# A change to a kernel

A Trainium2 kernel in raw Bass. Each change is traced through the code before it is run; then its result is given, and at the end why.

## The inputs

The reference program's inputs, by name, type and shape:

~~~text
L0_attn_x: float32 [4, 512, 256]
L0_attn_norm1_w: float32 [256]
L0_attn_wq: float32 [256, 128]
L0_attn_wk: float32 [256, 128]
L0_attn_wv: float32 [256, 256]
L0_attn_w_ig: float32 [256, 8]
L0_attn_b_ig: float32 [8]
L0_attn_w_fg: float32 [256, 8]
L0_attn_b_fg: float32 [8]
L0_attn_w_og: float32 [256, 256]
L0_attn_mh_w: float32 [256]
L0_attn_w_out: float32 [256, 256]
L0_attn_norm2_w: float32 [256]
L0_attn_w_gate: float32 [256, 1024]
L0_attn_w_up: float32 [256, 1024]
L0_attn_w_down: float32 [1024, 256]
L0_ffn_Wg: float32 [704, 256]
L0_ffn_Wu: float32 [704, 256]
L0_ffn_Wd: float32 [256, 704]
L0_ffn_Wr: float32 [8, 256]
L0_ffn_Ag: float32 [8, 16, 256]
L0_ffn_Bg: float32 [8, 704, 16]
L0_ffn_Au: float32 [8, 16, 256]
L0_ffn_Bu: float32 [8, 704, 16]
L0_ffn_Ad: float32 [8, 16, 704]
L0_ffn_Bd: float32 [8, 256, 16]
L1_attn_weight_qkv: float32 [768, 256]
L1_attn_weight_out: float32 [256, 256]
L1_ffn_w_gate: float32 [256, 1024]
L1_ffn_w_up: float32 [256, 1024]
L1_ffn_w_down: float32 [1024, 256]
~~~

## The kernel

This version passes the check below. Parts that the changes do not touch are left out, as marked.

~~~python
import concourse.bass as bass
from concourse import mybir
from contextlib import ExitStack
fp32 = mybir.dt.float32
fp32r = mybir.dt.float32r
ALU = mybir.AluOpType
ACT = mybir.ActivationFunctionType
AX = mybir.AxisListType
P = 128
B, S, D = 4, 512, 256
C = S // P
KD = D // P
F = 704
FB = -(-F // P)
# ... lines 15 to 19 left out
H = 8
# ... lines 21 to 23 left out
NF = FF // P
# ... lines 25 to 28 left out
    def __init__(self, sem, per, credit=0):
        self.sem, self.per, self.credit = sem, per, credit
    def at(self, turn, k):
        return turn * self.per + (k + self.credit)
class Steps:
    def __init__(self, sem, turn, per):
        self.sem, self.turn, self.per, self.n = sem, turn, per, 0
# ... lines 36 to 44 left out
class Map:
    def __init__(self, nc, at):
        self.nc, self.at = nc, at
    def __call__(self, name, shape, dt=fp32):
        n = 4
        for x in shape[1:]:
            n *= x
        t = self.nc.alloc_sbuf_tensor_at(name, shape, dt, offset=self.at)
        self.at += -(-n // 32) * 32
        assert self.at <= self.nc.sbuf_top, name
        return t
    def pair(self, name, shape):
        return self(name + "_hi", shape, fp32r), self(name + "_lo", shape, fp32r)
def f32(ap):
    return ap.bitcast(fp32)
# ... lines 60 to 77 left out
class Weights:
# ... lines 79 to 83 left out
    def split_high(self, act, first=0, end=None):
        for n in range(self.all)[first:end]:
# ... lines 86 to 89 left out
            self.nc.scalar.activation(p.hi, p.raw, ACT.Copy).then_inc(self.high, 1)
    def split_low(self, dve, first=0, end=None):
        for n in range(self.all)[first:end]:
            p = self.pieces[n]
            dve.wait_ge(self.high, n + 1)
            self.nc.vector.tensor_tensor(out=p.lo, in0=p.raw, in1=f32(p.hi), op=ALU.subtract).then_inc(self.low, 1)
# ... lines 96 to 100 left out
FFN_ROUTER, FFN_RANKS, FFN_GATE_UP, FFN_EXPAND, FFN_SQUEEZE, FFN_DOWN, FFN_BACK = KD * EW, KD * 2 * ER, KD * 2 * F, 2 * F + FT, FB * ER, FB * D, D
FFN_ALL = FFN_ROUTER + FFN_RANKS + FFN_GATE_UP + FFN_EXPAND + FFN_SQUEEZE + FFN_DOWN + FFN_BACK
# ... lines 103 to 109 stand in the diff
            return ctx.enter_context(nc.semaphore(name))
        def counted(name, per, credit=0):
            return Signal(sems(name), per, credit)
        psum = ctx.enter_context(nc.psum_tensor("bank", [P, 8, 512], fp32))
        g = Shared()
        keep = Map(nc, -(-nc.sbuf_base // KB) * KB)
        g.psum, g.bank = psum, [psum[:, n, :] for n in range(8)]
        g.sems, g.counted = sems, counted
        g.ident = keep("ident", [P, P])
        g.minus_half = keep("minus_half", [P, 16])
        g.expert_rank = keep("expert_rank", [P, C * E])
        g.cols = keep("cols", [P, 3, KD])
        g.norm1_col, g.norm2_col, g.mh_col = g.cols[:, 0, :], g.cols[:, 1, :], g.cols[:, 2, :]
        moment, g.roots = keep("moment", [P, B * C, 2]), keep("roots", [P, B, 2, C])
        g.moment, g.mean = moment, moment[:, :, 0]
        g.late_rstd, g.late_shift = keep("late_rstd", [P, B * C]), keep("late_shift", [P, B * C])
        g.y_sq, g.y_ms, g.y_rs = keep("y_sq", [P, C]), keep("y_ms", [P, C]), keep("y_rs", [P, C])
        res, xn = keep("res", [P, B * C, D]), keep("xn", [P, B * C, D])
        g.XN = keep.at - 4 * B * C * D
        g.res, g.xnf = res[:, :, :].rearrange("p t d -> p (t d)"), xn[:, :, :].rearrange("p t d -> p (t d)")
        g.W0 = -(-keep.at // KB) * KB
        g.LO = g.W0 + 4 * MLP_ALL
        g.F_HI = g.LO + 4 * FUSED_ALL
        g.FREE = g.F_HI + 4 * FFN_ALL
        fused_lo, g.fused_raw = Map(nc, g.LO)("fused_lo", [P, FUSED_ALL], fp32r), Map(nc, g.LO)("fused_raw", [P, FUSED_ALL])
        g.mlp_w = Map(nc, g.W0)("mlp_hi", [P, MLP_ALL], fp32r)[:, :], fused_lo[:, 0:MLP_ALL]
# ... lines 136 to 142 stand in the diff
        rest = fused_phase(nc, g, opening, l1)
        layer1_phase(nc, g, l1, rest, out)
def moments(nc, v, st, mean, var, t):
    nc.vector.tensor_tensor(out=t[0][:, :], in0=st[:, :, 1], in1=st[:, :, 4], op=ALU.add).then_inc(v.sem, v.one())
    nc.vector.tensor_tensor(out=t[1][:, :], in0=st[:, :, 1], in1=st[:, :, 4], op=ALU.subtract).then_inc(v.sem, v.one())
    nc.vector.tensor_tensor(out=t[2][:, :], in0=st[:, :, 2], in1=st[:, :, 5], op=ALU.add).then_inc(v.sem, v.one())
    nc.vector.wait_ge(v.sem, v.done())
    nc.vector.tensor_scalar(out=mean, in0=t[0][:, :], scalar1=0.5, scalar2=None, op0=ALU.mult).then_inc(v.sem, v.one())
# ... lines 151 to 154 left out
def mlstm_phase(nc, g, src, after, following):
    bank, ident = g.bank, g.ident
# ... lines 157 to 185 left out
    ys = [Map(nc, m.at)("m_ys0", [P, C, D]), Map(nc, m.at + 4 * H * P)("m_ys1", [P, C, D])]
# ... lines 187 to 189 left out
    eq = m("m_eq", [P, B, S - P])
    ends = m("m_ends", [P, B * C + C * R])
    gend, dec, dexp = ends[:, 0:B * C].rearrange("p (b c) -> p b c", b=B), m("m_dec", [P, B, C - 1]), m("m_dexp", [P, B, C - 1])
    state, part = m("m_state", [P, VW]), m("m_part", [P, VW])
# ... lines 194 to 199 stand in the diff
    gate_bias, gate_bias15 = m("gate_bias", [2 * R, 1]), m("gate_bias15", [2 * R, 1])
    st = m("m_st", [P, C, 6])
    vv, rr, shift = [m(f"m_vv{n}", [P, 2, C]) for n in range(2)], g.roots, m("m_shift", [P, B, C])
    raw_g = sq[:, 0:2, :].rearrange("p c d -> p (c d)")
    one, sg = g.sems, g.counted
# ... lines 205 to 214 left out
    const_ready, x_loaded, cols_loaded = one("m_const"), [one(f"m_x{n}") for n in range(B)], one("m_cols")
    NORM = 2 * C + 1
    norm_steps, vars_ready, rooted, shifted = one("m_norm"), sg("m_vars", 1), sg("m_rooted", 1), one("m_shifted")
    y_ready, yT_t, yT_hi, yT_lo, gated = [sg(f"m_y{n}", 1) for n in range(2)], sg("m_yTt", KD), sg("m_yThi", KD), sg("m_yTlo", KD), one("m_gated")
    act_rows, dve_rows, tables_t, act_tables, dve_tables = (one("m_" + n) for n in ("act_rows", "dve_rows", "tables_t", "act_tables", "dve_tables"))
# ... lines 220 to 226 stand in the diff
    k_t, q_t, kv_t, og_t = sg("m_k_t", 1), sg("m_q_t", 1), sg("m_kv_t", C), sg("m_og_t", 2)
    k_in, q_in, qt_in, kv_in, og_in = sg("m_k_in", 1), sg("m_q_in", 2), sg("m_qt", 1), sg("m_kv_in", 2 * C), sg("m_og_in", 2)
    masked, weight, ktil_ready = sg("m_masked", C), sg("m_weight", C), sg("m_ktil", 1)
    scores, PT_ready, intra, local = sg("m_scores", C), sg("m_PT", C), sg("m_intra", C), sg("m_local", C - 1)
    part_ready, state_ready, evicted = sg("m_part", C - 2), sg("m_state", C - 1), sg("m_evicted", 2 * C)
    ms_steps, powed, tot_read, h_ready, xn_ready = sg("m_ms", 10), sg("m_pow", 2), sg("m_tot_read", 2), sg("m_h", 2), sg("m_xn", C)
    ABS_N, SUM_SQ, MAX_N, SQ_N, MEAN = range(1, 6)
    hT_t, hT_hi, hT_lo, out_t, added = sg("m_hTt", 2), sg("m_hThi", 2 * KD), sg("m_hTlo", 2 * KD), sg("m_out_t", 2), sg("m_added", 2)
    score_banks = g.psum[:, 0:4, 0:2 * P]
    gate_bank, n_bank, local_bank = bank[4], bank[4], bank[5]
# ... lines 237 to 242 stand in the diff
    og_bank = lambda b, n: (bank[7], bank[6])[n] if b == 0 else bank[6]
    hT_bank = lambda b, f: (bank[7], bank[5], bank[6])[f] if b == B - 1 else bank[7]
    out_bank = lambda b, f: (bank[7], bank[4], bank[7])[f] if b == B - 1 else (bank[7], bank[6])[f]
    chunks_of = lambda b, f: (0, 2) if f == 0 else (2, 2) if b < B - 1 else (f + 1, 1)
    turned_h = lambda b, f: cut(hT[min(f, 1)], a, a, slice(0, 2 * P) if f == 0 or b < B - 1 else chunk(f - 1))
    per_head = lambda ap: ap.rearrange("p (h e) -> p h e", e=V1)
    chunk = lambda c: slice(c * P, (c + 1) * P)
# ... lines 250 to 255 left out
    with block:
        @block.sync
        def _(sp):
            for b in range(B):
                sp.dma_start(g.res[:, b * C * D:(b + 1) * C * D].rearrange("p (c d) -> p c d", d=D), g.x_in[:, tiles(b), :]).then_inc(x_loaded[b], 16)
            def spread_rows(n):
                b, c = divmod(n, C)
                if n >= RING:
                    sp.wait_ge(intra.sem, n - RING + 1)
                rows = scratch[of(b), chunk(c)].unsqueeze(0).to_broadcast([P, H, P])
                sp.dma_start(W[n % RING][:, :, :], rows).then_inc(loaded[n % RING], 16)
            sp.wait_ge(dve_rows, G_ROW)
            sp.dma_start(scratch, row[5][0:R, :]).then_inc(stored, 16)
            sp.wait_ge(stored, 16)
            sp.wait_ge(gated, 1)
            for n in range(RING):
                spread_rows(n)
            sp.wait_ge(tables_t, SPREAD_T + B - 1)
            sp.wait_ge(og_t.sem, og_t.at(0, 2))
            after.issue(sp, 0)
            for n in range(RING, N):
                spread_rows(n)
# ... lines 278 to 285 stand in the diff
                pe.wait_ge(y_ready[b % 2].sem, y_ready[b % 2].at(b // 2, 1))
                if b >= 2:
                    pe.wait_ge(yT_lo.sem, yT_lo.at(b - 2, KD))
                for k in range(KD):
                    for c in range(C):
                        last = nc.tensor.transpose(turn_banks[b % 2][k][:, chunk(c)], ys[b % 2][:, c, k * P:(k + 1) * P], ident[:, :])
                    last.then_inc(yT_t.sem, 1)
# ... lines 293 to 344 left out
            def turn_gates():
                pe.wait_ge(dve_rows, M_ROW)
                pe.wait_ge(act_rows, G_COPIED)
                for c in range(C):
                    last = nc.tensor.transpose(tg_bank[:, c * P:c * P + 3 * R], gr[:, chunk(c)], ident[0:3 * R, 0:3 * R])
                last.then_inc(tables_t, 1)
                pe.wait_ge(dve_rows, DIAG)
                nc.tensor.matmul(small_bank[:, ends_cols], ones_row[0:R, 0:P], diag[:, :, :].rearrange("r c n -> r (c n)"),
                                 start=True, stop=True)
                for b in range(B):
                    last = nc.tensor.matmul(small_bank[:, b * C:(b + 1) * C], head_spread[:, b, :], ends_of(row[5][0:R, :]), start=True, stop=True)
                last.then_inc(tables_t, 1)
                for b in range(B):
                    if b == 2:
                        project_k(1)
                        pe.wait_ge(act_tables, TG_IN)
                    elif b == 3:
                        pe.wait_ge(act_tables, ENDS_IN)
                    nc.tensor.matmul(spread_banks[b][:, 0:S - P], head_spread[:, b, :], qrow[:, :], start=True, stop=True).then_inc(tables_t, 1)
            def score(n):
                b, c = divmod(n, C)
                if n:
                    pe.wait_ge(PT_ready.sem, n)
# ... lines 368 to 458 left out
            project_q(1)
# ... lines 460 to 465 stand in the diff
                    project_k(b + 1)
# ... lines 467 to 513 left out
        def _(act):
            act.dma_start(g.cols[:, :, :], g.cols_in).then_inc(cols_loaded, 16)
            act.dma_start(gate_bias[:, :], g.bias_in).then_inc(cols_loaded, 16)
            fetch.issue(act, 0)
            act.wait_ge(x_loaded[0], 16)
            fetch.issue(act, 1)
            fetch.issue(act, 2)
            def turn_scale(b):
                act.wait_ge(shifted, b // 2 + 1)
                if b >= 2:
                    act.wait_ge(yT_t.sem, yT_t.at(b - 2, KD))
# ... lines 525 to 527 left out
            def high_y(b):
                for k in range(KD):
                    act.wait_ge(yT_t.sem, yT_t.at(b, k + 1))
                    nc.scalar.activation(yT[b][0][:, k, :], turn_banks[b % 2][k][:, :], ACT.Copy, scale=g.norm1_col[:, k:k + 1]).then_inc(yT_hi.sem, 1)
            def copy_k(b):
                act.wait_ge(k_t.sem, k_t.at(b, 1))
                nc.scalar.activation(kT[b % 2][:, :], k_bank[:, :], ACT.Copy).then_inc(k_in.sem, 1)
            def copy_q(b):
                act.wait_ge(q_t.sem, q_t.at(b, 1))
                for n in range(2):
                    nc.scalar.activation(q2[b % 2][:, n, :], q_bank(b)[:, :], ACT.Copy, scale=odd_even[:, n:n + 1]).then_inc(q_in.sem, 1)
            def copy_kv(b, c):
# ... lines 540 to 542 left out
                nc.scalar.activation(ktok[:, c, :], kv_bank(b, c)[:, Kc], ACT.Copy).then_inc(kv_in.sem, 1)
                nc.scalar.activation(per_head(v1[b % 2][:, c, :])[:, :, 0:DV], kv_bank(b, c)[:, P:NKV].rearrange("p (h e) -> p h e", e=DV),
                                     ACT.Copy).then_inc(kv_in.sem, 1)
# ... lines 546 to 559 left out
            def evict(b, c):
# ... lines 561 to 563 left out
                nc.scalar.activation(tot[:, c, :], n_bank[:, 0:VW], ACT.Copy).then_inc(evicted.sem, 1)
                nc.scalar.activation(sq[:, c, :].rearrange("p (h d) -> p h d", d=DV), per_head(n_bank[:, 0:VW])[:, :, 0:DV], ACT.Square).then_inc(evicted.sem, 1)
            def high_h(b, f):
                act.wait_ge(hT_t.sem, hT_t.at(b, f + 1))
                if b:
                    act.wait_ge(out_t.sem, out_t.at(b - 1, min(f, 1) + 1))
# ... lines 570 to 575 stand in the diff
            high_y(0)
            high_y(1)
# ... lines 578 to 597 left out
            nc.scalar.activation(gr[R:2 * R, :], row[5][0:R, :], ACT.Copy).then_inc(act_rows, 1)
# ... lines 599 to 601 left out
            act.wait_ge(tables_t, TG_T)
            nc.scalar.activation(tg[:, :, :], tg_bank[:, :].rearrange("p (c s) -> p c s", c=C)[:, :, 0:3 * R], ACT.Copy).then_inc(act_tables, 1)
            act.wait_ge(tables_t, ENDS_T)
            nc.scalar.activation(ends[:, :], small_bank[:, 0:B * C + C * R], ACT.Copy).then_inc(act_tables, 1)
            act.wait_ge(act_tables, TG_IN)
            nc.scalar.activation(ea[:, 1, :, :], tg[:, :, 2 * R:3 * R], ACT.Exp).then_inc(act_tables, 1)
            def decay_of_queries(b):
                act.wait_ge(tables_t, SPREAD_T + b)
                nc.scalar.activation(eq[:, b, :], spread_banks[b][:, 0:S - P], ACT.Exp, scale=-1.0).then_inc(eq_ready.sem, 1)
            act.wait_ge(dve_tables, DEC)
            nc.scalar.activation(dexp[:, :, :], dec[:, :, :], ACT.Exp).then_inc(act_tables, 1)
            decay_of_queries(0)
            decay_of_queries(1)
            act.wait_ge(dve_tables, GA)
            nc.scalar.activation(ea[:, 0, :, :], ga[:, :, :], ACT.Exp).then_inc(act_tables, 1)
            decay_of_queries(2)
            decay_of_queries(3)
            weights(0)
            copy_k(1)
            weights(1)
            copy_q(1)
            for b in range(B - 1):
# ... lines 624 to 639 left out
                evict(b, 2)
                high_h(b, 0)
# ... lines 642 to 647 stand in the diff
            weights(N - 1)
            evict(b, 1)
# ... lines 650 to 660 left out
        def _(pool):
            CONST = Steps(const_ready, 0, 0)
            def roots(b):
                pool.wait_ge(vars_ready.sem, vars_ready.at(b, 1))
                nc.gpsimd.tensor_tensor(out=rr[:, b, :, :].rearrange("p n c -> p (n c)"), in0=vv[b % 2][:, :, :].rearrange("p n c -> p (n c)"),
                                        in1=g.minus_half[:, 0:2 * C], op=ALU.pow).then_inc(rooted.sem, 1)
            def scale_x(b):
                pool.wait_ge(rooted.sem, rooted.at(b, 1))
                if b >= 2:
                    pool.wait_ge(yT_t.sem, yT_t.at(b - 2, KD))
                for c in range(C):
                    last = nc.gpsimd.tensor_scalar(out=ys[b % 2][:, c, :], in0=x_of(b, c), scalar1=g.mean[:, b * C + c:b * C + c + 1],
                                                   scalar2=rr[:, b, 1, c:c + 1], op0=ALU.subtract, op1=ALU.mult)
                last.then_inc(y_ready[b % 2].sem, 1)
# ... lines 675 to 695 left out
            nc.gpsimd.memset(ident[:, :], 0.0).then_inc(CONST.sem, CONST.one())
# ... lines 697 to 736 left out
            pool.wait_ge(act_tables, EA_K)
# ... lines 738 to 758 left out
        def _(dve):
            by_pair = lambda t: t[:, :, :].rearrange("p (r n) s -> p r (n s)", n=2)
            def statistics(b):
                w = Steps(norm_steps, b, NORM)
                dve.wait_ge(x_loaded[b], 16)
# ... lines 764 to 769 left out
                if b >= 2:
                    dve.wait_ge(rooted.sem, rooted.at(b - 2, 1))
# ... lines 772 to 968 left out
class Hidden:
# ... lines 970 to 972 left out
        self.gate_up = gate_up
# ... lines 974 to 988 left out
    def act_silu(self, act, i, u, gate):
        r = slice(0, self.rows(u))
        act.wait_ge(self.gate_up.sem, self.gate_up.at(i, u + 1))
        act.wait_ge(self.hidden.sem, self.hidden.at(i, u - 1))
        self.nc.scalar.activation(self.s[u % 2][r, :], gate[r, :], ACT.Silu).then_inc(self.silu.sem, 1)
    def act_hi(self, act, i, u):
        act.wait_ge(self.hidden.sem, self.hidden.at(i, u + 1))
        self.nc.scalar.activation(self.unit(i, u)[0], self.product(i, u), ACT.Copy).then_inc(self.hi.sem, 1)
# ... lines 997 to 1001 left out
    def dve_lo(self, dve, i, u):
        hi, lo = self.unit(i, u)
        dve.wait_ge(self.hi.sem, self.hi.at(i, u + 1))
        self.nc.vector.tensor_tensor(out=lo, in0=self.product(i, u), in1=f32(hi), op=ALU.subtract).then_inc(self.lo.sem, 1)
class Opening:
    def __init__(self, nc, g, fetch):
        self.nc, self.g, self.fetch = nc, g, fetch
        at = [0]
        for n in (FFN_ROUTER, FFN_RANKS, FFN_GATE_UP, FFN_EXPAND, FFN_SQUEEZE, FFN_DOWN, FFN_BACK):
            at.append(at[-1] + n)
        self.at = at
# ... lines 1013 to 1040 left out
        self.ys, self.junk = spare("f_ys0", [P, C, D]), Map(nc, spare.at + 4 * KD * S)("f_junk0", [P, D])
        sg = g.counted
        self.squared, self.ms_ready, self.powed, self.y_ready = sg("f_sq", C), sg("f_ms", 1), sg("f_pow", 1), sg("f_y", C)
        self.yT_t, self.yT_hi, self.yT_lo = sg("f_yTt", KD), sg("f_yThi", KD), sg("f_yTlo", KD)
        self.bank = lambda k: g.bank[2 + k]
        self.gate_up = sg("h_gate_up", units)
        self.pgu = [t[:, 0:MLP_GATE_UP].rearrange("p (u k n f) -> p u k n f", u=NF, k=KD, n=2) for t in g.mlp_w]
    def gates(self, pe, u):
# ... lines 1049 to 1053 left out
        last.then_inc(self.gate_up.sem, 1)
    def turn_y(self, pe):
        pe.wait_ge(self.y_ready.sem, self.y_ready.at(0, C))
        for k in range(KD):
            for c in range(C):
                last = self.nc.tensor.transpose(self.bank(k)[:, c * P:(c + 1) * P], self.ys[:, c, k * P:(k + 1) * P], self.g.ident[:, :])
            last.then_inc(self.yT_t.sem, 1)
# ... lines 1061 to 1065 left out
    def high_y(self, act):
        for k in range(KD):
            act.wait_ge(self.yT_t.sem, self.yT_t.at(0, k + 1))
            self.nc.scalar.activation(self.yT[0][:, k, :], self.bank(k)[:, :], ACT.Copy, scale=self.g.norm2_col[:, k:k + 1]).then_inc(self.yT_hi.sem, 1)
# ... lines 1070 to 1080 left out
    def low_y(self, dve):
        for k in range(KD):
            dve.wait_ge(self.yT_hi.sem, self.yT_hi.at(0, k + 1))
            self.nc.vector.scalar_tensor_tensor(out=self.yT[1][:, k, :], in0=self.bank(k)[:, :], scalar=self.g.norm2_col[:, k:k + 1],
                                                in1=f32(self.yT[0][:, k, :]), op0=ALU.mult, op1=ALU.subtract).then_inc(self.yT_lo.sem, 1)
def fused_phase(nc, g, opening, l1):
    bank, ident = g.bank, g.ident
# ... lines 1088 to 1092 left out
    at = opening.at
# ... lines 1094 to 1111 left out
    yT = opening.yT
    m = Map(nc, g.FREE + 2 * 4 * KD * S)
# ... lines 1114 to 1120 stand in the diff
    op0.append(m.pair("f_op1", [P, S]))
    xT = m.pair("f_xT", [P, KD, S])
    low = [m.pair(f"f_a{n}", [P, S]) for n in range(2)]
    mask = m("f_mask", [P, 2, S])
# ... lines 1125 to 1129 left out
    minus_mean = m("f_minus_mean", [P, C])
    st, mean, var, vv = m("f_st", [P, C, 6]), m("f_mean", [P, C]), m("f_var", [P, C]), m("f_vv", [P, C])
# ... lines 1132 to 1143 stand in the diff
    zprod, zsum, zhi, zlo, experts_done = sg("f_zprod", 2), sg("f_zsum", 1), sg("f_zhi", 1), sg("f_zlo", 1), sg("f_experts", 1)
    both, acc_free, late_ready, late_done = sg("f_both", 1), sg("f_accfree", 2), sg("f_late", 1), sg("f_late_done", 2)
    NPRE, NLATE = 17, 11
    pre_sem, late_steps = g.sems("f_pre"), sg("f_late_steps", NLATE)
# ... lines 1148 to 1152 left out
    turn_bank = low_bank = [bank[4], bank[5]]
    acc = [bank[6], bank[7]]
    assert side(B - 1, U - 2) == 0 and side(0, 0) == 0
    chunk = lambda c: slice(c * P, (c + 1) * P)
    tile_of = lambda i, c, n=1: slice((i * C + c) * D, (i * C + c + n) * D)
    tiles = lambda i: slice(i * C, (i + 1) * C)
    block = nc.Block()
# ... lines 1160 to 1165 stand in the diff
        @block.tensor
        def _(pe):
            pe.sem_inc(hid.down.sem, hid.down.credit)
# ... lines 1169 to 1171 left out
            def turn_y(i):
                pe.wait_ge(y_ready.sem, y_ready.at(i, C))
                pe.wait_ge(hid.hidden.sem, hid.hidden.at(i - 1, TURN - 1))
                for k in range(KD):
# ... lines 1176 to 1189 stand in the diff
                pe.wait_ge(hid.hidden.sem, hid.hidden.at(i, u if u == TURN else u - 1))
                if u == TURN + 1 and i < B - 1:
# ... lines 1192 to 1201 left out
                if packed(u):
# ... lines 1203 to 1209 left out
                    last.then_inc(hid.gate_up.sem, 1)
# ... lines 1211 to 1218 left out
                last.then_inc(hid.gate_up.sem, 1)
            def down(i, u):
                b, t = order[u]
                h = hid.unit(i, u)
                pe.wait_ge(hid.lo.sem, hid.lo.at(i, u + 1))
# ... lines 1224 to 1234 left out
                else:
                    if b == 0:
                        pe.wait_ge(mask_in.sem, mask_in.at(i, t))
                        known_weights(i, "squeeze")
                    last = product(nc, low_bank[t - 1][:, :], cut(wad, slice(0, width(b)), b), h, b == 0, b == FB - 1)
# ... lines 1240 to 1245 stand in the diff
                last.then_inc(lg_ready.sem, 1)
                ranks(i, 0)
# ... lines 1248 to 1258 left out
            def turn_mask(i, n):
# ... lines 1260 to 1266 left out
                last.then_inc(mask_t.sem, 1)
# ... lines 1268 to 1273 left out
            for i in range(B):
                for u in range(U):
                    if i or u:
                        gates(i, u)
                    if u < 2 and i:
                        down(i - 1, U - 2 + u)
                    elif u in (4, 5) and i:
                        down(i, 2 * u - 8)
# ... lines 1282 to 1290 stand in the diff
                    elif u == 4:
                        turn_router(i)
# ... lines 1293 to 1304 left out
            pe.wait_ge(hid.hidden.sem, hid.hidden.at(B - 1, U - 1))
# ... lines 1306 to 1308 left out
        def _(act):
# ... lines 1310 to 1313 left out
            def square(i, c):
                nc.scalar.activation(junk[:, :], g.xnf[:, tile_of(i, c)], ACT.Square, accum_out=sq[:, c:c + 1]).then_inc(squared.sem, 1)
# ... lines 1316 to 1321 left out
            def high_y(i):
                for k in range(KD):
# ... lines 1324 to 1332 stand in the diff
            def high_ranks(i, n):
                act.wait_ge(a_done.sem, a_done.at(i, n + 1))
                nc.scalar.activation(low[n][0][:, :], turn_bank[1][:, :], ACT.Copy).then_inc(a_hi.sem, 1)
# ... lines 1336 to 1338 left out
            def copy_mask(i, n):
                act.wait_ge(mask_t.sem, mask_t.at(i, n + 3))
                nc.scalar.activation(mask[:, n, :], turn_bank[n][:, :], ACT.Copy).then_inc(mask_in.sem, 1)
            def high_z(i):
                act.wait_ge(zsum.sem, zsum.at(i, 1))
                nc.scalar.activation(z[0][:, :], mask[:, 0, :], ACT.Copy).then_inc(zhi.sem, 1)
# ... lines 1345 to 1376 left out
            hid.act_hi(act, B - 1, U - 1)
            l1.first.high(act)
        @block.gpsimd
        def _(pool):
            def root(i):
# ... lines 1382 to 1388 stand in the diff
                pool.wait_ge(late_ready.sem, late_ready.at(i, 1))
                nc.gpsimd.tensor_tensor(out=g.late_rstd[:, tiles(i)], in0=vv[:, :], in1=g.minus_half[:, 0:C], op=ALU.pow).then_inc(late_done.sem, 1)
# ... lines 1391 to 1399 left out
        def _(dve):
            dve.sem_inc(hid.hidden.sem, hid.hidden.credit)
# ... lines 1402 to 1410 left out
            def scale_y(i):
                dve.wait_ge(powed.sem, powed.at(i, 1))
                dve.wait_ge(mask_t.sem, mask_t.at(i - 1, 4))
# ... lines 1414 to 1426 stand in the diff
                    nc.vector.scalar_tensor_tensor(out=yT[1][:, k, :], in0=y_bank(i, k)[:, :], scalar=g.norm2_col[:, k:k + 1],
                                                   in1=f32(yT[0][:, k, :]), op0=ALU.mult, op1=ALU.subtract).then_inc(yT_lo.sem, 1)
# ... lines 1429 to 1435 stand in the diff
            def ranked_first(found, one_hot, n, w):
                nc.vector.tensor_reduce(out=tiny[n][:, :], in_=per_token(found), op=ALU.max, axis=AX.X).then_inc(w.sem, w.one())
# ... lines 1438 to 1442 left out
            def first_expert(i, w):
# ... lines 1444 to 1446 left out
                nc.vector.tensor_tensor(out=per_token(small[0]), in0=lgv, in1=expand(tiny[0][:, :], E), op=ALU.subtract).then_inc(centred.sem, 1)
# ... lines 1448 to 1455 left out
            def second_expert(i, w):
# ... lines 1457 to 1463 left out
                nc.vector.scalar_tensor_tensor(out=sel[:, 1, :], in0=small[6][:, :], scalar=2.0, in1=sel[:, 0, :], op0=ALU.mult, op1=ALU.subtract).then_inc(w.sem, w.one())
# ... lines 1465 to 1479 left out
            def operands(i, t):
                dve.wait_ge(mask_t.sem, mask_t.at(i, t + 1))
                for n in range(2):
                    for part in range(2):
                        out = (op0 if t == 0 else low)[n][part]
                        nc.vector.tensor_tensor(out=out[:, :], in0=f32(low[n][part][:, :]), in1=turn_bank[t][:, :], op=ALU.mult).then_inc(ops[t].sem, 1)
            def weigh_experts(i):
                dve.wait_ge(hid.down.sem, hid.down.at(i, U))
                for t in range(2):
                    nc.vector.tensor_tensor(out=mask[:, t, :], in0=low_bank[t][:, :], in1=mask[:, t, :], op=ALU.mult).then_inc(zprod.sem, 1)
                dve.wait_ge(zprod.sem, zprod.at(i, 2))
                nc.vector.tensor_tensor(out=mask[:, 0, :], in0=mask[:, 0, :], in1=mask[:, 1, :], op=ALU.add).then_inc(zsum.sem, 1)
            def low_z(i):
                dve.wait_ge(zhi.sem, zhi.at(i, 1))
                nc.vector.tensor_tensor(out=z[1][:, :], in0=mask[:, 0, :], in1=f32(z[0][:, :]), op=ALU.subtract).then_inc(zlo.sem, 1)
            def add(i):
                dve.wait_ge(both.sem, both.at(i, 1))
                dve.wait_ge(experts_done.sem, experts_done.at(i, 1))
                dve.wait_ge(hid.down.sem, hid.down.at(i, U))
# ... lines 1499 to 1501 left out
            def late_statistics(i):
                w = Steps(late_steps.sem, i, NLATE)
                for c in range(C):
                    dve.wait_ge(acc_free.sem, acc_free.at(i, c // 2 + 1))
                    nc.vector.bn_stats(out=st[:, c, :], in_=g.res[:, tile_of(i, c)]).then_inc(w.sem, w.one())
# ... lines 1507 to 1509 left out
                moments(nc, w, st, mean[:, :], var[:, :], tiny)
                nc.vector.tensor_scalar(out=minus_mean[:, :], in0=mean[:, :], scalar1=-1.0, scalar2=None, op0=ALU.mult).then_inc(w.sem, w.one())
# ... lines 1512 to 1519 stand in the diff
                    hid.dve_hidden(dve, i, u, up(i, u))
                    if u:
                        hid.dve_lo(dve, i, u - 1)
                    elif i:
                        hid.dve_lo(dve, i - 1, U - 1)
# ... lines 1525 to 1550 left out
                    if i < B - 1:
                        if u == 10:
# ... lines 1553 to 1560 stand in the diff
            hid.dve_lo(dve, B - 1, U - 1)
            l1.first.low(dve)
    rest = Shared()
    rest.zprod, rest.zsum, rest.zhi, rest.zlo, rest.back, rest.back_added = zprod, zsum, zhi, zlo, experts_done, acc_free
# ... lines 1565 to 1570 left out
    at = Map(nc, g.W0 + 4 * L1_ALL)
# ... lines 1572 to 1595 left out
class FirstTile:
    def __init__(self, nc, g):
        self.nc, self.g, self.early = nc, g, B - 1
        old = Map(nc, g.XN)
        self.xs, self.xT, self.spare = old("l_xs", [P, B, D]), old.pair("l_xT0", [P, KD, S]), old
        sg = g.counted
        self.x_ready, self.xT_t, self.xT_hi, self.xT_lo = sg("l_x", 1, 1), sg("l_xTt", KD, KD), sg("l_xThi", KD, KD), sg("l_xTlo", KD, KD)
        self.banks = [g.bank[0], g.bank[1]]
        self.cols = slice(0, self.early * P)
# ... lines 1605 to 1610 left out
    def turn(self, pe):
        pe.wait_ge(self.x_ready.sem, self.x_ready.at(0, 0))
        for k in range(KD):
            for l in range(self.early):
                last = self.nc.tensor.transpose(self.banks[k][:, l * P:(l + 1) * P], self.xs[:, l, k * P:(k + 1) * P], self.g.ident[:, :])
            last.then_inc(self.xT_t.sem, 1)
    def high(self, act):
        for k in range(KD):
            act.wait_ge(self.xT_t.sem, self.xT_t.at(0, k + 1 - KD))
            self.nc.scalar.activation(self.xT[0][:, k, self.cols], self.banks[k][:, self.cols], ACT.Copy).then_inc(self.xT_hi.sem, 1)
    def low(self, dve):
        for k in range(KD):
            dve.wait_ge(self.xT_hi.sem, self.xT_hi.at(0, k + 1 - KD))
            self.nc.vector.tensor_tensor(out=self.xT[1][:, k, self.cols], in0=self.banks[k][:, self.cols], in1=f32(self.xT[0][:, k, self.cols]),
                                         op=ALU.subtract).then_inc(self.xT_lo.sem, 1)
def layer1_phase(nc, g, splitting, rest, out):
    bank, ident = g.bank, g.ident
    a = slice(None)
    bf16 = mybir.dt.bfloat16
    L = B
# ... lines 1631 to 1637 left out
    xs, o = first.xs, first.spare("l_o", [P, L, D])
# ... lines 1639 to 1656 left out
    sg = g.counted
    x_ready, xT_t, xT_hi, xT_lo = first.x_ready, first.xT_t, first.xT_hi, first.xT_lo
    zprod, zsum, zhi, zlo, back, back_added = rest.zprod, rest.zsum, rest.zhi, rest.zlo, rest.back, rest.back_added
# ... lines 1660 to 1667 left out
    gate_up, silu, hidden, absed = sg("l_gu", NF), sg("l_silu", NF), sg("l_hid", NF, 2), sg("l_abs", NF)
    compared, voted, kept = sg("l_ge", 3 * NG, 1), sg("l_voted", 4 * NG), sg("l_kept", NF)
    hi, lo, down = sg("l_hi", NF), sg("l_lo", NF), sg("l_down", NF, GP)
    out_ready, stored = sg("l_out", 1, 1), sg("l_stored", 16)
    maxed, summed_up, inverted, half_out = sg("l_max", 1), sg("l_sum", 1), sg("l_inv", 1), sg("l_half", 1)
    acc, turn_bank = [bank[6], bank[7]], [bank[4], bank[5]]
    gate, up = (lambda u: bank[0 if u % 2 == 0 else 2]), (lambda u: bank[1 if u % 2 == 0 else 3])
    tile_of = lambda i, l: slice((l * C + i) * D, (l * C + i + 1) * D)
# ... lines 1676 to 1681 left out
    with block:
# ... lines 1683 to 1693 left out
        def _(pe):
# ... lines 1695 to 1717 left out
            def project_first(l):
                xT, x = xTs[0], slice(l * P, (l + 1) * P)
# ... lines 1720 to 1738 left out
            def turn_x(i):
                pe.wait_ge(x_ready.sem, x_ready.at(i, 1))
                for k in range(KD):
                    for l in range(L):
                        last = nc.tensor.transpose(turn_bank[k][:, l * P:(l + 1) * P], xs[:, l, k * P:(k + 1) * P], ident[:, :])
                    last.then_inc(xT_t.sem, 1)
            def project(i):
                xT = xTs[i % 2]
# ... lines 1747 to 1756 left out
            def units(i, u):
                xT = xTs[i % 2]
# ... lines 1759 to 1999 left out
        def _(dve):
# ... lines 2001 to 2097 left out
            def low_o(i):
                for k in range(KD):
                    dve.wait_ge(oT_hi.sem, oT_hi.at(i, k + 1))
                    nc.vector.tensor_tensor(out=oT[1][:, k, :], in0=turn_bank[k][:, :], in1=f32(oT[0][:, k, :]), op=ALU.subtract).then_inc(oT_lo.sem, 1)
# ... lines 2102 to 2188 left out
def kernel(**inputs):
# ... lines 2190 to 2202 left out
    both = _np.stack([turned(f("Wg"), P), turned(f("Wu"), P)], axis=2)
# ... lines 2204 to 2218 left out
    units = lambda a: by_rows(a).reshape(P, KD, NF, P).transpose(0, 2, 1, 3)
    mlp = flat(_np.stack([units(m("w_gate")), units(m("w_up"))], axis=3), by_rows(m("w_down")))
    quad = lambda a: by_rows(a).reshape(P, KD, FF // 4, 4).transpose(0, 1, 3, 2)
    layer1 = flat(turned(l("attn_weight_qkv"), P),
                  _np.stack([quad(l("ffn_w_gate")), quad(l("ffn_w_up"))], axis=2),
# ... lines 2224 to 2230 stand in the diff
    args = [nc.dram_tensor(name, a.shape, mybir.dt.from_np(a.dtype), kind="ExternalInput").ap() for name, a in arrays.items()]
    out = nc.dram_tensor("out_x", (P, B * C, D), fp32, kind="ExternalOutput").ap()
    program(nc, *args, out)
    got = _run(nc, [arrays], core_ids=[0]).results[0]["out_x"]
    return _np.ascontiguousarray(_np.asarray(got).transpose(1, 0, 2).reshape(B, S, D))
~~~

## The check

Each version is built for the chip and then run in the instruction-level simulator with its race detector on. The run must end, and the outputs must be finite and agree with the reference within bounds. A version can fail by a data race, a semaphore race, a deadlock, NaN or inf, wrong values, a read of memory that it has not written, or a refusal by the build. The simulator fills memory that was never written with NaN and refuses most reads of bytes that still belong to an earlier tile. The race detector takes semaphore waits and drains, with what follows from them, as order. Queue order serves between TensorE's matmuls and transposes, except in the row-tile case below; on another engine it does not order a compute instruction's write after an earlier compute instruction's read, whatever the distance. It also counts as data races, when nothing orders them, two engines on one PSUM bank and 32-partition quadrant, reads included; two matmuls from different row tiles of one tiling mode into one bank and quadrant; and two Pool instructions in which different Q7 cores both read or both write the same 16 partitions, the cores being counted from each operand's start partition. A wait on an engine's compute instruction covers its earlier compute instructions. Most reads of SBUF or PSUM bytes last written under another tensor's name are refused, padding included.

## Change 1, to the kernel above

~~~diff
--- before.py
+++ after.py
@@ -103,7 +103,7 @@
 FUSED_ALL = MLP_ALL + FFN_ALL
 L1_QKV, L1_OUT, L1_GATE_UP, L1_DOWN = KD * 3 * D, KD * D, KD * 2 * FF, NF * D
 L1_ALL = L1_QKV + L1_OUT + L1_GATE_UP + L1_DOWN
-def program(nc, x_in, cols_in, bias_in, mlstm_in, fused_in, layer1_in, out):
+def program(nc, x_in, turned_x_in, cols_in, bias_in, mlstm_in, fused_in, layer1_in, out):
     ctx = ExitStack()
     with ctx:
         def sems(name):
@@ -136,7 +136,8 @@
         g.ffn_w = Map(nc, g.F_HI)("ffn_hi", [P, FFN_ALL], fp32r)[:, :], fused_lo[:, MLP_ALL:FUSED_ALL]
         cuts = (0, 7168, 9216, 11264, FUSED_ALL)
         for_fused = Fetch(sems, "fused", [[(g.fused_raw[:, a:b], fused_in[:, a:b])] for a, b in zip(cuts, cuts[1:])])
-        g.x_in, g.cols_in, g.bias_in = x_in, cols_in, bias_in
+        g.x_in, g.turned_x_in, g.cols_in, g.bias_in = x_in, turned_x_in, cols_in, bias_in
+        g.x_rows = nc.dram_tensor("x_rows", (2, B, S), fp32, kind="Internal").ap()
         l1 = layer1_weights(nc, g, layer1_in)
         opening = Opening(nc, g, for_fused)
         mlstm_phase(nc, g, mlstm_in, for_fused, opening)
@@ -194,6 +195,7 @@
     den = [[m(f"m_den{p}{n}", [P, 2 * H if p < 2 else H]) for n in range(6)] for p in range(3)]
     tot, sq, hh = m("m_tot", [P, C, VW]), m("m_sq", [P, C, D]), m("m_hh", [P, C, D])
     hT = [m.pair(f"m_hT{n}", [P, KD, 2 * P]) for n in range(2)]
+    x_rows = Map(nc, m.at)("m_x_rows", [2 * B * C, 2, P])
     gr, diag, qrow = m("m_gr", [3 * R, S]), m("m_diag", [R, C, R]), m("m_qrow", [R, S - P])
     head_spread, ones_row = m("head_spread", [R, B, P]), m("ones_row", [2 * R, S])
     head_mask, odd_even = m("head_mask", [P, H]), m("odd_even", [P, 2])
@@ -220,7 +222,8 @@
     TANH, U, HALF, LN, G_COPIED = range(1, 6)
     Y1, SLACK, SOFT0, SOFT1, F_SUM, A_ROW, G_ROW, Q_ROW, M_ROW, DIAG = range(1, 11)
     TG_T, ENDS_T, SPREAD_T = range(1, 4)
-    TG_IN, ENDS_IN, EA_M, DEXP, EA_K = range(1, 6)
+    ROWS_T = SPREAD_T + B
+    TG_IN, ENDS_IN, EA_M, DEXP, EA_K, ROWS_IN = range(1, 7)
     DEC, GA = range(1, 3)
     IDENT_READY, CONSTANTS = 3, 28
     eq_ready, stored, loaded = sg("m_eq", 1), one("m_stored"), [one(f"m_W_loaded{n}") for n in range(RING)]
@@ -237,6 +240,7 @@
     turn_banks = [[bank[0], bank[1]], [bank[2], bank[3]]]
     tg_bank, small_bank, spread_banks = bank[0], bank[1], [bank[2], bank[3], bank[0], bank[1]]
     ends_cols = slice(B * C, B * C + C * R)
+    rows_banks = [bank[2][0:B * C, S - P:S], bank[3][0:2 * B * C, S - P:S]]
     k_bank = bank[6]
     q_bank = lambda b: bank[7] if b else bank[5]
     kv_bank = lambda b, c: (bank[7], bank[6], bank[7], bank[6])[c] if b == 0 else (bank[6], bank[6], bank[7], bank[7])[c]
@@ -278,8 +282,13 @@
                 if n in (9, 13):
                     sp.wait_ge(og_t.sem, og_t.at((n - 5) // 4, 2))
                     after.issue(sp, (n - 5) // 4)
+            sp.wait_ge(act_tables, ROWS_IN)
+            sp.dma_start(g.x_rows[0].rearrange("b (c s) -> (b c) s", s=P), x_rows[0:B * C, 0, :]).then_inc(stored, 16)
+            for b in range(B):
+                sp.dma_start(g.x_rows[1, b].rearrange("(c s) -> c s", s=P), x_rows[2 * b * C:(2 * b + 1) * C, 1, :]).then_inc(stored, 16)
             sp.wait_ge(og_t.sem, og_t.at(B - 1, 2))
             after.issue(sp, B - 1)
+            sp.wait_ge(stored, 16 * (B + 2))
         @block.tensor
         def _(pe):
             def turn_y(b):
@@ -460,6 +469,9 @@
             pe.wait_ge(dve_tables, GA)
             pe.wait_ge(splitting.low, splitting.all)
             score(0)
+            pe.wait_ge(rooted.sem, rooted.at(B - 1, 1))
+            nc.tensor.transpose(rows_banks[0], g.mean, ident[:, :])
+            nc.tensor.transpose(rows_banks[1], rr[:, :, :, :].rearrange("p b n c -> p (b n c)"), ident[:, :]).then_inc(tables_t, 1)
             for b in range(B - 1):
                 n = b * C
                 if b:
@@ -570,6 +582,10 @@
                 w = chunks_of(b, f)[1] * P
                 for k in range(KD):
                     nc.scalar.activation(turned_h(b, f)[0][:, k, :], hT_bank(b, f)[:, k * w:(k + 1) * w], ACT.Copy, scale=g.mh_col[:, k:k + 1]).then_inc(hT_hi.sem, 1)
+            def copy_x_rows():
+                act.wait_ge(tables_t, ROWS_T)
+                nc.scalar.activation(x_rows[0:B * C, 0, :], rows_banks[0], ACT.Copy)
+                nc.scalar.activation(x_rows[:, 1, :], rows_banks[1], ACT.Copy).then_inc(act_tables, 1)
             splitting.split_high(act, 0, 1)
             turn_scale(1)
             act.wait_ge(cols_loaded, 32)
@@ -642,6 +658,8 @@
                 output_gate(b + 1, 1)
                 weights(n + 5)
                 evict(b, 3)
+                if b == 0:
+                    copy_x_rows()
             b = B - 1
             weights(N - 2)
             evict(b, 0)
@@ -1114,7 +1132,8 @@
     spread_at = m.at
     selx = m("f_selx", [P, 4, C * E * RK])
     over = Map(nc, spread_at)
-    xs, ys = over("f_xs", [P, C, D]), over("f_ys", [P, C, D])
+    xw, ys = over("f_xw", [P, KD, S]), over("f_ys", [P, C, D])
+    x_rows = Map(nc, spread_at + 4 * KD * S)("f_x_rows", [P, 2, S])
     lg = Map(nc, spread_at + 4 * C * D)("f_lg", [EW, S])
     op0 = [m.pair("f_op0", [P, S])]
     z = Map(nc, m.at).pair("f_z", [P, S])
@@ -1132,12 +1151,14 @@
     order = [("mlp", u) for u in range(NF)] + [(b0 + n, t) for b0 in range(0, FB, 2) for t in range(3) for n in range(2)]
     U = len(order)
     TURN = U - 6
+    LAST_BASE = order.index((FB - 1, 0))
     rows = lambda u: P if order[u][0] == "mlp" else width(order[u][0])
     hid = Hidden(nc, g, "h", U, 4, rows, m, opening.gate_up)
     sg = g.counted
     squared, ms_ready, powed, y_ready = opening.squared, opening.ms_ready, opening.powed, opening.y_ready
     yT_t, yT_hi, yT_lo = opening.yT_t, opening.yT_hi, opening.yT_lo
-    xs_ready, xT_t, xT_hi, xT_lo = (sg("f_" + n, 2) for n in ("xs", "xTt", "xThi", "xTlo"))
+    x_scaled, xT_hi, xT_lo = (sg("f_" + n, 2) for n in ("xs", "xThi", "xTlo"))
+    x_loaded = sg("f_xl", 32)
     lg_ready, lg_copied, lgT, centred, exped = (sg("f_" + n, 1) for n in ("lg", "lgc", "lgT", "cent", "exp"))
     a_done, a_hi, a_lo = sg("f_a", 2), sg("f_ahi", 2), sg("f_alo", 2)
     spread, mask_t, mask_in, ops = sg("f_spread", 4), sg("f_maskt", 4), sg("f_maskin", 2), [sg("f_ops1", 4), sg("f_ops2", 4)]
@@ -1160,6 +1181,13 @@
     with block:
         @block.sync
         def _(sp):
+            for i in range(B):
+                if i:
+                    sp.wait_ge(mask_t.sem, mask_t.at(i - 1, 4))
+                sp.dma_start(xw[:, :, :], g.turned_x_in[:, i]).then_inc(x_loaded.sem, 16)
+                if i:
+                    sp.wait_ge(yT_t.sem, yT_t.at(i, KD))
+                sp.dma_start(x_rows[:, :, :], g.x_rows[:, i, :].unsqueeze(0).to_broadcast([P, 2, S])).then_inc(x_loaded.sem, 16)
             sp.wait_ge(hid.down.sem, hid.down.at(B - 1, NF))
             for n in range(len(l1.fetch.groups)):
                 l1.fetch.issue(sp, n)
@@ -1176,14 +1204,6 @@
                     for c in range(C):
                         last = nc.tensor.transpose(y_bank(i, k)[:, chunk(c)], ys[:, c, k * P:(k + 1) * P], ident[:, :])
                     last.then_inc(yT_t.sem, 1)
-            def turn_x(i):
-                pe.wait_ge(xs_ready.sem, xs_ready.at(i, 2))
-                if i:
-                    pe.wait_ge(zsum.sem, zsum.at(i - 1, 1))
-                for k in range(KD):
-                    for c in range(C):
-                        last = nc.tensor.transpose(turn_bank[k][:, chunk(c)], xs[:, c, k * P:(k + 1) * P], ident[:, :])
-                    last.then_inc(xT_t.sem, 1)
             def gates(i, u):
                 b, t = order[u]
                 w = P if b == "mlp" else width(b)
@@ -1240,6 +1260,8 @@
                 last.then_inc(hid.down.sem, 1)
             def router_and_ranks(i):
                 pe.wait_ge(xT_lo.sem, xT_lo.at(i, KD))
+                if i:
+                    pe.wait_ge(zprod.sem, zprod.at(i - 1, 2))
                 known_weights(i, "ranks")
                 for k in range(KD):
                     last = product(nc, turn_bank[0][0:EW, :], cut(wr, a, k), cut(xT, a, k), k == 0, k == KD - 1)
@@ -1282,9 +1304,7 @@
                         down(i, 2 * u - 7)
                     elif u >= (6 if i else 2):
                         down(i, u - 2)
-                    if u == 2:
-                        turn_x(i)
-                    elif u == 3:
+                    if u == 3:
                         if i:
                             experts_back(i - 1)
                         router_and_ranks(i)
@@ -1324,9 +1344,11 @@
                     act.wait_ge(yT_t.sem, yT_t.at(i, k + 1))
                     nc.scalar.activation(yT[0][:, k, :], y_bank(i, k)[:, :], ACT.Copy, scale=g.norm2_col[:, k:k + 1]).then_inc(yT_hi.sem, 1)
             def high_x(i):
-                for k in range(KD):
-                    act.wait_ge(xT_t.sem, xT_t.at(i, k + 1))
-                    nc.scalar.activation(xT[0][:, k, :], turn_bank[k][:, :], ACT.Copy).then_inc(xT_hi.sem, 1)
+                act.wait_ge(x_scaled.sem, x_scaled.at(i, 2))
+                if i:
+                    act.wait_ge(hid.gate_up.sem, hid.gate_up.at(i - 1, LAST_BASE + 1))
+                for k in range(KD):
+                    nc.scalar.activation(xT[0][:, k, :], xw[:, k, :], ACT.Copy).then_inc(xT_hi.sem, 1)
             def copy_router(i):
                 act.wait_ge(lg_ready.sem, lg_ready.at(i, 1))
                 nc.scalar.activation(lg[:, :], turn_bank[0][0:EW, :], ACT.Copy).then_inc(lg_copied.sem, 1)
@@ -1382,7 +1404,7 @@
                 pool.wait_ge(ms_ready.sem, ms_ready.at(i, 1))
                 nc.gpsimd.tensor_tensor(out=rs[:, :], in0=ms[:, :], in1=g.minus_half[:, 0:C], op=ALU.pow).then_inc(powed.sem, 1)
             def sum_x(i):
-                pool.wait_ge(xs_ready.sem, xs_ready.at(i, 2))
+                pool.wait_ge(x_scaled.sem, x_scaled.at(i, 2))
                 at = g.res[:, tile_of(i, 0, C)]
                 nc.gpsimd.tensor_tensor(out=at, in0=at, in1=g.xnf[:, tile_of(i, 0, C)], op=ALU.add).then_inc(both.sem, 1)
             def late(i):
@@ -1414,13 +1436,12 @@
                 for c in range(C):
                     nc.vector.tensor_scalar(out=ys[:, c, :], in0=g.xnf[:, tile_of(i, c)], scalar1=rs[:, c:c + 1],
                                             scalar2=None, op0=ALU.mult).then_inc(y_ready.sem, 1)
-            def norm_x(i, half):
-                if i:
-                    dve.wait_ge(mask_t.sem, mask_t.at(i - 1, 4))
-                for c in (2 * half, 2 * half + 1):
-                    last = nc.vector.tensor_scalar(out=xs[:, c, :], in0=g.res[:, tile_of(i, c)], scalar1=g.mean[:, i * C + c:i * C + c + 1],
-                                                   scalar2=g.roots[:, i, 0, c:c + 1], op0=ALU.subtract, op1=ALU.mult)
-                last.then_inc(xs_ready.sem, 1)
+            def centre_x(i):
+                dve.wait_ge(x_loaded.sem, x_loaded.at(i, 32))
+                nc.vector.tensor_tensor(out=xw[:, :, :], in0=xw[:, :, :], in1=x_rows[:, 0, :].unsqueeze(1).to_broadcast([P, KD, S]), op=ALU.subtract).then_inc(x_scaled.sem, 1)
+            def scale_x(i):
+                dve.wait_ge(x_scaled.sem, x_scaled.at(i, 1))
+                nc.vector.tensor_tensor(out=xw[:, :, :], in0=xw[:, :, :], in1=x_rows[:, 1, :].unsqueeze(1).to_broadcast([P, KD, S]), op=ALU.mult).then_inc(x_scaled.sem, 1)
             def low_y(i):
                 for k in range(KD):
                     dve.wait_ge(yT_hi.sem, yT_hi.at(i, k + 1))
@@ -1429,7 +1450,7 @@
             def low_x(i):
                 for k in range(KD):
                     dve.wait_ge(xT_hi.sem, xT_hi.at(i, k + 1))
-                    nc.vector.tensor_tensor(out=xT[1][:, k, :], in0=turn_bank[k][:, :], in1=f32(xT[0][:, k, :]), op=ALU.subtract).then_inc(xT_lo.sem, 1)
+                    nc.vector.tensor_tensor(out=xT[1][:, k, :], in0=xw[:, k, :], in1=f32(xT[0][:, k, :]), op=ALU.subtract).then_inc(xT_lo.sem, 1)
             def low_ranks(i, n):
                 dve.wait_ge(a_hi.sem, a_hi.at(i, n + 1))
                 nc.vector.tensor_tensor(out=low[n][1][:, :], in0=turn_bank[1][:, :], in1=f32(low[n][0][:, :]), op=ALU.subtract).then_inc(a_lo.sem, 1)
@@ -1512,8 +1533,8 @@
                 nc.vector.tensor_scalar(out=vv[:, :], in0=var[:, :], scalar1=1e-5, scalar2=None, op0=ALU.add).then_inc(late_ready.sem, 1)
                 w.close("late statistics")
             splitting.split_low(dve, opening.OPEN, known["mlp_down"])
-            norm_x(0, 0)
-            norm_x(0, 1)
+            centre_x(0)
+            scale_x(0)
             for i in range(B):
                 w = Steps(pre_sem, i, NPRE)
                 for u in range(U):
@@ -1553,8 +1574,10 @@
                             mean_square(i + 1)
                         elif u == 14:
                             scale_y(i + 1)
-                        elif u in (15, 16):
-                            norm_x(i + 1, u - 15)
+                        elif u == U - 3:
+                            centre_x(i + 1)
+                        elif u == U - 2:
+                            scale_x(i + 1)
                     split(i, u)
                     if i == B - 1:
                         l1.split_low(dve, *SPLIT_NEXT.get(u, (0, 0)))
@@ -2224,7 +2247,7 @@
                   turned(l("attn_weight_out"), P),
                   l("ffn_w_down").reshape(2, P, 4, D).transpose(1, 0, 2, 3))
     cols = _np.stack([m(n).reshape(KD, P).T for n in ("norm1_w", "norm2_w", "mh_w")], axis=1)
-    arrays = {"in_x": m("x").reshape(B * C, P, D).transpose(1, 0, 2), "in_cols": cols,
+    arrays = {"in_x": m("x").reshape(B * C, P, D).transpose(1, 0, 2), "in_turned_x": m("x").transpose(2, 0, 1).reshape(KD, P, B, S).transpose(1, 2, 0, 3), "in_cols": cols,
               "in_bias": _np.concatenate([m("b_ig")] * B + [m("b_fg")] * B).reshape(-1, 1), "in_mlstm": mlstm, "in_fused": flat(mlp, ffn), "in_layer1": layer1}
     arrays = {name: _np.ascontiguousarray(a) for name, a in arrays.items()}
     nc = _bacc.Bacc("TRN2", target_bir_lowering=False, num_devices=1)
~~~

### Trace

1. The diff in order.
   - `program` gains `turned_x_in`, and a DRAM scratch `g.x_rows` (2, B, S) is added.
   - The mLSTM phase adds SBUF `x_rows` [32, 2, 128] at `m.at`, without advancing the map.
   - `ROWS_T = SPREAD_T + B` and `ROWS_IN` (6) are added.
   - `rows_banks` are bank 2 partitions 0:16 and bank 3 partitions 0:32, columns 384:512.
   - SP gains five stores on `stored` and a final wait. PE gains two transposes after `score(0)`. ACT gains `copy_x_rows` after the b = 0 trip.
   - The fused phase replaces `xs` with `xw`, adds `x_rows` over the bytes of `ys`, and adds `x_loaded` and `x_scaled`. SP loads appear, `turn_x` is removed and `high_x` gains waits.
   - The router waits on `zprod`. `centre_x` and `scale_x` replace `norm_x`. The host adds `in_turned_x`.

2. Counts on `tables_t`. PE increments once after the gate transposes (1), once after the ends matmuls (2), then four times for the spreads (3 to 6). The new transpose gives 7, and `ROWS_T = 3 + 4 = 7`. On `act_tables` the increments are TG_IN 1, ENDS_IN 2, EA_M 3, DEXP 4 and EA_K 5, all issued by ACT before its b loop. The copy gives 6 = ROWS_IN. Both close.

3. Count on `stored`. The scratch store gives 16, the mean store 16 and four root stores 64, for 96 in total. The wait is `16 * (B + 2)` = 96, so it needs every store. The DRAM scratch is complete before SP leaves the phase.

4. Shapes of the row transposes. `g.mean` is [128, 16] with step 2, output [16, 128]. `rr` flattened is [128, 32], output [32, 128]. Column index b·8 + n·4 + c puts n = 0 of batch b at rows 8b to 8b+3, which is `x_rows[2*b*C:(2*b+1)*C]`. The stores read only partitions and planes that `copy_x_rows` wrote. `pe.wait_ge(rooted.sem, rooted.at(B - 1, 1))` covers the roots. These values are right.

5. SBUF `x_rows` takes 1024 bytes per partition over the start of `gr`, which is 2048 bytes. The printed PE reader of `gr` is `turn_gates`, whose transposes precede the ROWS_T transpose on PE, and ACT waits ROWS_T. Other readers of `gr` may stand in left-out lines. The printed ones close.

6. PSUM banks 2 and 3. `score_banks = g.psum[:, 0:4, 0:2 * P]`, so scores occupy columns 0:256 of banks 0 to 3 on all partitions. The row outputs occupy columns 384:512 of banks 2 and 3, in quadrant 0. Bytes are disjoint and a later `first_mm` clears bits, not data, so the values survive. Is the bank free of other engines, though? The Trainium skill's PSUM page says that a collision is by bank and quadrant even at disjoint columns, reads included.

7. First trip at the transposes. PE issues `score(0)`, then waits only `rooted.at(B - 1, 1)`, which concerns Pool's early normalisation work, and then writes banks 2 and 3. The consumer of score 0 is released by the completion of `score(0)`, and `pe.wait_ge(PT_ready.sem, n)` in `score(n)` shows that PE must wait for that consumer before touching these banks again. For n = 1 that wait is `PT_ready` ≥ 1. The new transposes sit ahead of it, with no `PT_ready` wait.

8. Could the consumer be ordered after the transposes instead? It would have to wait on something PE completes later. `tables_t` at ROWS_T is awaited only in `copy_x_rows`, at the end of ACT's b = 0 trip. `weights(0)` and `weights(1)` come earlier on ACT. A consumer of `scores` at count 1 may therefore read banks 2 and 3 in quadrant 0 while PE transposes into them. The consumer's lines are left out, so a further PE wait there cannot be excluded, but no printed wait supplies it.

9. The other side, ACT's read. `copy_x_rows` follows `evict(0, 3)` and waits `tables_t` ≥ 7, satisfied long before. It reads bank 2 partitions 0:16 and bank 3 partitions 0:32. By then ACT has issued `weights(5)`, so PE and the score consumer are in the neighbourhood of chunks 4 and 5, both using banks 0 to 3. The next score waits `PT_ready`, a sign that the previous scores were consumed, and nothing printed there waits `act_tables` ≥ ROWS_IN. The only printed waiter on ROWS_IN is SP. The consumer's read of the chunk 4 scores in the same banks is thus unordered with the ACT copies. Even where one score is ordered before the copy through `evict`, the following one has no printed edge after it.

10. Fused loads. `xw` has 2·512·4 = 4096 bytes at `spread_at`. `x_rows` starts at +4096 and takes 4096, the bytes of `ys`. For i = 0, `ys` of this phase is not yet written, since the opening has its own `f_ys0`. For i ≥ 1 the row load waits `yT_t.at(i, KD)`, after `ys` was transposed, and the `xw` load waits `mask_t.at(i - 1, 4)`, after the masks were turned. `x_loaded.at(i, 32)` needs both DMAs, 32(i + 1), so sharing the semaphore is harmless.

11. Is there a cycle? `turn_y(i + 1)` stands at TURN - 1 = U - 7, while `centre_x` is at U - 3 and `scale_x` at U - 2 on DVE. The load waits only for work of earlier units. `scale_x` waits count 1 of `x_scaled`, ordering the in-place write. No cycle appears.

12. Removed `turn_x` waits. `high_x` waits `x_scaled` 2, and `gate_up` up to LAST_BASE + 1 of i - 1, so `xT` is no longer read by PE. `router_and_ranks` takes over the bank guard with `zprod.at(i - 1, 2)`, after both reads of `low_bank`. `low_x` follows `xT_hi`. `lg` overlays `x_rows`, but its copy follows `lg_ready`, hence `xT_lo`, hence `scale_x`. These close.

13. Host layout: [D, B, S] reshaped to (KD, P, B, S) and transposed to (P, B, KD, S); `[:, i]` is [P, KD, S]. This matches `xw`.

14. Weighing. Counts, shapes, scratch traffic and the fused phase hold. The fault is the parking of row outputs in banks 2 and 3 while the scores cycle through them: the transposes after `score(0)` have no `PT_ready` wait, and ACT's late copy is unguarded against the score consumer. The first is met earlier. The forecast is a data race in the form of a PSUM bank conflict, with some doubt because the score consumer's lines are left out.

Verdict before the run: it fails with a data race (chance of passing: 13 in 100).

### Result

The version failed with a data race.

~~~text
PsumBankConflict: PSUM bank conflict (core 0): DVE READ(bank) and the earlier PE WRITE(bank) both use PSUM bank 2, partitions 0-31, and nothing orders them: the earlier instruction is PE instruction #146 and engine DVE is only synchronized with PE instructions through #145.
Prior Instruction I-404 :  PE Matmult wait:S[m_rooted]>=4 out=[dt.float32@bank_set+1408:[[4096, 16], [1, 128]]] in=[dt.float32@ident_49_set:[[128, 128], [1, 128]], dt.float32@moment_53_set:[[32, 128], [2, 16]]] start_tensor_calc=True stop_tensor_calc=True is_transpose=True tile_size=(128, 32) tile_position=(0, 0) 
Current Instruction I-1793 : DVE TensorTensor wait:S[m_weight]>=1 out=[dt.float32@m_W0_123_set:[[1024, 128], [1, 1024]]] in=[dt.float32@bank_set:[[4096, 128], [512, 4], [1, 256]], dt.float32@m_W0_123_set:[[1024, 128], [1, 1024]]] op=AluOpType.mult  update:S[m_PT]++1
~~~

## Trying a fix

Step 7 found it, and step 9 the late copy: I-404, PE's `g.mean` transpose into bank 2, has no edge to I-1793, DVE's read of `score_banks`. Both row transposes and `copy_x_rows` need a window before `score(0)`, closed by `eq_ready` and `ROWS_IN`.

~~~diff
--- before.py
+++ after.py
@@ -468,9 +468,11 @@
             project_q(1)
             pe.wait_ge(dve_tables, GA)
-            pe.wait_ge(splitting.low, splitting.all)
-            score(0)
             pe.wait_ge(rooted.sem, rooted.at(B - 1, 1))
+            pe.wait_ge(eq_ready.sem, eq_ready.at(1, 1))
             nc.tensor.transpose(rows_banks[0], g.mean, ident[:, :])
             nc.tensor.transpose(rows_banks[1], rr[:, :, :, :].rearrange("p b n c -> p (b n c)"), ident[:, :]).then_inc(tables_t, 1)
+            pe.wait_ge(splitting.low, splitting.all)
+            pe.wait_ge(act_tables, ROWS_IN)
+            score(0)
             for b in range(B - 1):
                 n = b * C
@@ -633,4 +635,5 @@
             decay_of_queries(2)
             decay_of_queries(3)
+            copy_x_rows()
             weights(0)
             copy_k(1)
@@ -659,6 +662,4 @@
                 weights(n + 5)
                 evict(b, 3)
-                if b == 0:
-                    copy_x_rows()
             b = B - 1
             weights(N - 2)
~~~

`eq_ready` at 2 frees banks 2 and 3 from ACT's spread reads, and `ROWS_IN` puts the copies before every score write and DVE read. The counts stay 7 and 6. Earlier reuse of the bytes of `gr`, a cycle through left-out lines and untested fused-phase waits remain as risks. A pass is more likely than not. Chance of passing: 70 in 100.

The patched version passed the check.

The pass confirms that the phase closes without a race or a deadlock; it was not run on a chip. The patch cures the fault and keeps the whole change. In exchange, `score(0)` now waits for both row transposes and for ACT's row copies. "Need a window before `score(0)`" is too strong: a window between later scores, closed on both sides, could also serve. The `eq_ready` wait was not tested alone.

## Why change 1 failed

The rule that decides is the one in the check and on the Trainium skill's PSUM page: two engines conflict by bank and 32-partition quadrant, so disjoint columns do not help. Before the change, the next PE write to the score banks waited `PT_ready`, which DVE raises with its read.

A chip would be harmed when the two overlap in time: the page records PSUM_COLLISION and wrong read data for disjoint columns too. This was not run on a chip.

The trace in hindsight. The forecast was right. Steps 6 and 7 decided it, and both hold. Step 8 left open a further PE wait in the unprinted consumer; the message settles that DVE is synchronised only through #145. Step 9's second race, ACT's late copy of banks 2 and 3 beside later scores, was neither confirmed nor excluded by the failing run, which stopped at the first conflict. The patched version has no such copy: it now stands ahead of `weights(0)`, and PE waits for it before `score(0)`. Steps 5, 8 and 9 rested partly on left-out lines. The patched version leaves the fused-phase lines of steps 10 to 12 unchanged and passed, so the simulator raised nothing there.

To carry over. When a change parks a small result in unused columns of a PSUM bank that another engine reads, check that the new TensorE write, and the copy that later takes the result out, are each ordered either before or after every access that another engine makes to that bank and quadrant. A wait on the reader's semaphore is one way; finishing the write and the copy before the reader may start, as the patch does, is another. The conflict goes by bank and quadrant and not by column.
